# Reworking the decay kernel's tile-total reduction, its transpose through PSUM, and the fused mask step on the Vector engine

A Trainium2 kernel in raw Bass, reviewed for correctness before it was run.

## The reference

~~~python
import numpy as np
import jax
import jax.numpy as jnp
def _softmax(x, axis=-1):
    return jax.nn.softmax(x, axis=axis)
def _gelu(x):
    return jax.nn.gelu(x, approximate=True)
def _silu(x):
    return jax.nn.silu(x)
def _sigmoid(x):
    return jax.nn.sigmoid(x)
def _layernorm(x, axis=-1, eps=1e-05):
    m = jnp.mean(x, axis=axis, keepdims=True)
    v = jnp.var(x, axis=axis, keepdims=True)
    return (x - m) / jnp.sqrt(v + eps)
def _scatter_add(tgt, idx, src, axis=0):
    return tgt.at[idx].add(src)
def _segment_sum(src, seg, n):
    return jax.ops.segment_sum(src, seg, n)
kernel_name = 'mk_adj_preln_d1_adj_r2_474416'
def setup_inputs(seed: int=0):
    np.random.seed(seed)
    _w = jnp.asarray
    def _rec_inputs():
        import jax
        import jax.numpy as jnp
        _gk = jax.random.key(seed)
        x = -9.806e-05 + 1 * jax.random.normal(jax.random.fold_in(_gk, 1), (4096, 64), jnp.float32)
        _a = jax.random.bernoulli(jax.random.fold_in(_gk, 2), 0.00390625, (4096, 4096))
        _af = _a.astype(jnp.float32)
        adj = _af
        return (x, adj)
    x, adj = _rec_inputs()
    def _L0_gnn_setup():
        import jax, jax.numpy as jnp
        import numpy as np
        N, D_IN, D_OUT = (4096, 64, 64)
        MAX_NEIGH = 100
        DECAY = 0.5
        key = jax.random.key(seed)
        k1, k2, k3, k4 = jax.random.split(key, 4)
        stdv = 1.0 / np.sqrt(D_OUT)
        inputs = {'input': jax.random.normal(k1, (N, D_IN), dtype=jnp.float32), 'adj': jax.random.randint(k2, (N, N), 0, 2).astype(jnp.float32), 'weight': jax.random.uniform(k3, (D_IN, D_OUT), minval=-stdv, maxval=stdv, dtype=jnp.float32), 'bias': jax.random.uniform(k4, (D_OUT,), minval=-stdv, maxval=stdv, dtype=jnp.float32)}
        return inputs
    _L0_gnn_all = _L0_gnn_setup()
    _L0_gnn_in = {k: v for k, v in _L0_gnn_all.items() if k in ('weight', 'bias')}
    del _L0_gnn_all
    return {'x': x, 'adj': adj, 'L0_gnn_weight': _L0_gnn_in['weight'], 'L0_gnn_bias': _L0_gnn_in['bias']}
def reference(x, adj, L0_gnn_weight, L0_gnn_bias):
    import jax
    import jax.numpy as jnp
    def _L0_gnn_ref(input, adj, weight, bias):
        import jax, jax.numpy as jnp
        import numpy as np
        N, D_IN, D_OUT = (4096, 64, 64)
        MAX_NEIGH = 100
        DECAY = 0.5
        support = input @ weight
        mask = (adj != 0).astype(support.dtype)
        rank = jnp.cumsum(mask, axis=1)
        deg = rank[:, -1:]
        k = jnp.minimum(deg, float(MAX_NEIGH))
        pos = rank - (deg - k)
        w = mask * jnp.where(pos > 0, DECAY ** (k - pos), 0.0)
        out = w @ support + bias
        return out
    h = jnp.maximum(_layernorm(x, axis=-1), 0.0)
    x = x + _L0_gnn_ref(h, adj, L0_gnn_weight, L0_gnn_bias)
    return x
_drawn_inputs = setup_inputs
def setup_inputs(seed=0):
    import zlib
    import numpy as np
    out = dict(_drawn_inputs(seed))
    spreads = {}
    factors = {}
    for name, (base, spread) in spreads.items():
        noise = np.random.default_rng([zlib.crc32(name.encode()), seed]).standard_normal(out[name].shape)
        drawn = base * np.exp(spread * noise) if base else spread * noise
        out[name] = jnp.asarray(drawn.astype(out[name].dtype))
    for name, factor in factors.items():
        out[name] = (out[name] * factor).astype(out[name].dtype)
    return out
~~~

## The kernel before

This version passed the check below.

~~~python
import concourse.bass as bass
from concourse import mybir
from contextlib import ExitStack
def gnn_decay_kernel(nc, x, adj, weight, bias, out):
    fp32 = mybir.dt.float32
    bf16 = mybir.dt.bfloat16
    i16 = mybir.dt.int16
    ALU = mybir.AluOpType
    ACT = mybir.ActivationFunctionType
    AX = mybir.AxisListType
    N, D = x.shape
    P = 128
    T = N // P
    NT = N // P
    GT = 4
    NG = NT // GT
    NC = GT
    LAG = T // 2
    AHEAD = 3
    MAX_NEIGH = 100
    STEP = 128.0
    OWN = 128 * STEP
    FUSED = (2, 7)
    SCALE = 2.0 ** (127 - MAX_NEIGH)
    EPS = 1e-5
    LEVELS = T.bit_length() - 1
    RND = 4
    RT = T // RND
    ROUNDS = range(RND - 1, -1, -1)
    adj_t = adj.rearrange("(q n) j -> n q j", n=NT)
    out_p = out.rearrange("(q m k) d -> m q k d", m=NT // 2, k=2)
    ctx = ExitStack()
    with ctx:
        def sb(name, shape, dt):
            return ctx.enter_context(nc.sbuf_tensor(name, shape, dt))
        def pb(name, shape, dt):
            return ctx.enter_context(nc.psum_tensor(name, shape, dt))
        def sem(name):
            return ctx.enter_context(nc.semaphore(name))
        adj_f = sb("adj_f", [P, GT, N], fp32)
        masks = sb("masks", [P, 2, GT, N], bf16)
        part_sums = [sb(f"part_sums{l}", [P, 2 * P, T >> (l + 1)], bf16) for l in range(LEVELS - 1)]
        totals = sb("totals", [P, 2, GT, P], bf16)
        totals_t = sb("totals_t", [P, 2, GT, P], bf16)
        w_t = sb("w_t", [P, NC, 2, P], bf16)
        support = sb("support", [P, T, 3, D], bf16)
        bias_b = sb("bias_b", [P, D], fp32)
        sum_a = sb("sum_a", [P, 2, D], fp32)
        sum_b = sb("sum_b", [P, 2, D], fp32)
        x_sb = sb("x_sb", [P, T, D], fp32)
        xb = x_sb
        cen = sb("cen", [P, T, D], fp32)
        h = cen
        h_t = sb("h_t", [P, T // 2, P], fp32)
        rest = sb("rest", [P, T, D], fp32)
        sq = rest
        row_sum = sb("row_sum", [P, T], fp32)
        mean = sb("mean", [P, T], fp32)
        sq_sum = sb("sq_sum", [P, T], fp32)
        var_eps = sb("var_eps", [P, T], fp32)
        std, rough, newton_a, newton_b = (sb(n, [P, T], fp32) for n in ("std", "rough", "newton_a", "newton_b"))
        rstd = sb("rstd", [P, T], fp32)
        w2 = sb("w2", [P, P], fp32)
        ident_f = sb("ident_f", [P, P], fp32)
        ident = sb("ident", [P, P], bf16)
        diag_past = sb("diag_past", [P, P], bf16)
        behind = sb("behind", [P, P], bf16)
        ones = sb("ones", [P, P], bf16)
        offset = sb("offset", [P, P], bf16)
        chain = [pb(f"chain{c}", [P, 512], fp32) for c in range(NC)]
        acc = pb("acc", [P, 2, 2, 512], fp32)
        def support_ps(n):
            return (chain[2], chain[3], acc[:, 1, 0, :], acc[:, 1, 1, :])[n]
        x_loaded = sem("x_loaded")
        bias_loaded = sem("bias_loaded")
        weight_loaded = sem("weight_loaded")
        adj_loaded = [sem(f"adj_loaded{k}") for k in range(GT)]
        zeroed = sem("zeroed")
        w2_zeroed = sem("w2_zeroed")
        consts_ready = sem("consts_ready")
        ln_step = sem("ln_step")
        sum_ready = sem("sum_ready")
        mean_ready = sem("mean_ready")
        cen_ready = sem("cen_ready")
        sq_ready = sem("sq_ready")
        std_ready = sem("std_ready")
        h_ready = sem("h_ready")
        h_turned = sem("h_turned")
        h_t_ready = sem("h_t_ready")
        support_ps_ready = sem("support_ps_ready")
        high_ready = sem("high_ready")
        rest_ready = sem("rest_ready")
        low_ready = sem("low_ready")
        middle_ready = sem("middle_ready")
        mask_ready = sem("mask_ready")
        halved = sem("halved")
        fused = sem("fused")
        totals_ready = sem("totals_ready")
        totals_turned = sem("totals_turned")
        totals_t_ready = sem("totals_t_ready")
        chain_ready = [sem(f"chain_ready{c}") for c in range(NC)]
        w_ready = [sem(f"w_ready{c}") for c in range(NC)]
        pair_ready = sem("pair_ready")
        low_added = sem("low_added")
        middle_added = sem("middle_added")
        xb_ready = sem("xb_ready")
        rows_done = sem("rows_done")
        stored = sem("stored")
        block = ctx.enter_context(nc.Block())
        @block.sync
        def _(sp):
            sp.dma_start(x_sb[:, :, :], x.rearrange("(p t) d -> p t d", t=T)).then_inc(x_loaded, 16)
            for k in range(GT):
                sp.dma_start(adj_f[:, k, :], adj_t[k]).then_inc(adj_loaded[k], 16)
            with sp.Fori(1, NG) as g:
                for k in range(GT):
                    sp.wait_ge(mask_ready, GT * g + (k + 1 - GT))
                    sp.dma_start(adj_f[:, k, :], adj_t[GT * g + k]).then_inc(adj_loaded[k], 16)
            with sp.Fori(0, 2 * NG) as q:
                sp.wait_ge(rows_done, q + 1)
                sp.dma_start(out_p[q], xb[:, bass.ds(2 * q, 2), :]).then_inc(stored, 16)
            sp.wait_ge(stored, 16 * 2 * NG)
        @block.gpsimd
        def _(pool):
            nc.gpsimd.memset(w2[:, :], 0.0).then_inc(w2_zeroed, 1)
            nc.gpsimd.memset(ident_f[:, :], 0.0).then_inc(zeroed, 1)
            nc.gpsimd.memset(ident[:, :], 0.0).then_inc(zeroed, 1)
            nc.gpsimd.memset(diag_past[:, :], 0.0).then_inc(zeroed, 1)
            nc.gpsimd.memset(behind[:, :], -STEP / OWN).then_inc(zeroed, 1)
            nc.gpsimd.memset(ones[:, :], 1.0).then_inc(consts_ready, 1)
            nc.gpsimd.memset(offset[:, :], -(OWN - MAX_NEIGH * STEP) / P).then_inc(consts_ready, 1)
            pool.wait_ge(zeroed, 4)
            for m, value in ((ident_f, 1.0), (ident, 1.0), (diag_past, -(OWN + STEP) / OWN)):
                nc.gpsimd.affine_select(out=m[:, :], in_=m[:, :], compare_op=ALU.not_equal, fill=value, base=0,
                                        pattern=[[-1, P]], channel_multiplier=1).then_inc(consts_ready, 1)
            nc.gpsimd.affine_select(out=behind[:, :], in_=behind[:, :], compare_op=ALU.is_gt, fill=0.0, base=0,
                                    pattern=[[-1, P]], channel_multiplier=1).then_inc(consts_ready, 1)
            pool.wait_ge(mean_ready, 1)
            nc.gpsimd.tensor_tensor(cen[:, :, :], x_sb[:, :, :], mean[:, :].unsqueeze(2).to_broadcast([P, T, D]),
                                    ALU.subtract).then_inc(cen_ready, 1)
            pool.wait_ge(ln_step, 7)
            pool.wait_ge(cen_ready, 1)
            for r in ROUNDS:
                ts = slice(r * RT, (r + 1) * RT)
                nc.gpsimd.tensor_tensor(h[:, ts, :], cen[:, ts, :],
                                        rstd[:, ts].unsqueeze(2).to_broadcast([P, RT, D]),
                                        ALU.mult).then_inc(h_ready, 1)
            for n, r in enumerate(ROUNDS):
                ts = slice(r * RT, (r + 1) * RT)
                if n:
                    pool.wait_ge(rest_ready, n + 1)
                    nc.gpsimd.tensor_copy(support[:, ts, 1, :], rest[:, ts, :]).then_inc(middle_ready, 1)
                pool.wait_ge(middle_ready, n + 1)
                nc.gpsimd.tensor_tensor(support[:, ts, 2, :], rest[:, ts, :], support[:, ts, 1, :],
                                        ALU.subtract).then_inc(low_ready, 1)
            pool.wait_ge(bias_loaded, 16)
            nc.gpsimd.tensor_tensor(xb[:, :, :], x_sb[:, :, :],
                                    bias_b[:, :].unsqueeze(1).to_broadcast([P, NT, D]),
                                    ALU.add).then_inc(xb_ready, 1)
        @block.scalar
        def _(act):
            act.wait_ge(w2_zeroed, 1)
            act.dma_start(w2[0:D, 0:D], weight).then_inc(weight_loaded, 16)
            act.dma_start(w2[D:2 * D, D:2 * D], weight).then_inc(weight_loaded, 16)
            act.dma_start(bias_b[:, :], bias.rearrange("(a d) -> a d", a=1).to_broadcast([P, D]))\
               .then_inc(bias_loaded, 16)
            act.wait_ge(cen_ready, 1)
            nc.scalar.activation(sq[:, :, :], cen[:, :, :], ACT.Square).then_inc(sq_ready, 1)
            act.wait_ge(ln_step, 2)
            nc.scalar.activation(std[:, :], var_eps[:, :], ACT.Sqrt).then_inc(std_ready, 1)
            def turn_h(n):
                r = ROUNDS[n]
                act.wait_ge(h_turned, n + 1)
                nc.scalar.activation(h_t[:, 4 * r:4 * r + 4, :],
                                     acc[:, 1, n % 2, :].rearrange("p (a b) -> p a b", a=4),
                                     ACT.Relu).then_inc(h_t_ready, 1)
            def high_part(n):
                r = ROUNDS[n]
                act.wait_ge(support_ps_ready, n + 1)
                nc.scalar.activation(support[:, r * RT:(r + 1) * RT, 0, :],
                                     support_ps(n).rearrange("p (t d) -> p t d", d=D),
                                     ACT.Copy, scale=SCALE).then_inc(high_ready, 1)
            def middle_part(n):
                ts = slice(ROUNDS[n] * RT, (ROUNDS[n] + 1) * RT)
                act.wait_ge(rest_ready, n + 1)
                nc.scalar.activation(support[:, ts, 1, :], rest[:, ts, :], ACT.Copy).then_inc(middle_ready, 1)
            def turn_out(v, i):
                b, p = i // 2 % 2, i % 2
                act.wait_ge(totals_turned, 4 * v + (i + 1))
                nc.scalar.activation(totals_t[:, b, 2 * p:2 * p + 2, :],
                                     acc[:, b, p, 6 * D:6 * D + P].bitcast(bf16).rearrange("p (k i) -> p k i", k=2),
                                     ACT.Copy).then_inc(totals_t_ready, 1)
            def weigh(c, n, slot):
                act.wait_ge(chain_ready[c], n + 1)
                nc.scalar.activation(w_t[:, c, slot, :].bitcast(i16), chain[c][:, :P],
                                     ACT.Relu).then_inc(w_ready[c], 1)
            def phase(v, i, first, last):
                for n in range(LAG):
                    if n == LAG - AHEAD + 1 and i + 1 < 2 * NG:
                        turn_out(v, i + 1)
                    for c in range(NC):
                        m = LAG * (i - c // 2) + n
                        if not (first and c >= 2) and not (last and c < 2):
                            weigh(c, 4 * LAG * v + m, m % 2)
            for n in range(RND):
                turn_h(n)
                if n:
                    high_part(n - 1)
            middle_part(0)
            turn_out(0, 0)
            high_part(RND - 1)
            phase(0, 0, True, False)
            for i in (1, 2, 3):
                phase(0, i, False, False)
            with act.Fori(0, NG // 2 - 2) as v:
                for i in (4, 5, 6, 7):
                    phase(v, i, False, False)
            for i in range(2 * NG - 4, 2 * NG + 1):
                phase(0, i, False, i == 2 * NG)
        @block.vector
        def _(dve):
            dve.wait_ge(x_loaded, 16)
            nc.vector.reduce_sum(row_sum[:, :], x_sb[:, :, :], AX.X).then_inc(sum_ready, 1)
            dve.wait_ge(sum_ready, 1)
            nc.vector.tensor_scalar(mean[:, :], row_sum[:, :], 1.0 / D, None, ALU.mult).then_inc(mean_ready, 1)
            def mask(v, i, h2):
                b, k, g = i // 2 % 2, i % 2 * 2 + h2, i // 2
                dve.wait_ge(adj_loaded[k], 32 * v + 16 * (g + 1))
                if g >= 2:
                    dve.wait_ge(chain_ready[k], 2 * T * v + T * (g - 1))
                nc.vector.tensor_scalar(masks[:, b, k, :], adj_f[:, k, :], 0.0, OWN,
                                        ALU.not_equal, ALU.mult).then_inc(mask_ready, 1)
            def tiles(i):
                b, p = i // 2 % 2, i % 2
                return masks[:, b, 2 * p:2 * p + 2, :].rearrange("q k (p t) -> q (k p) t", t=T)
            def halve(v, i, l):
                b, p = i // 2 % 2, i % 2
                half = T >> (l + 1)
                if l:
                    dve.wait_ge(halved, 4 * (LEVELS - 1) * v + ((LEVELS - 1) * i + l))
                    src = part_sums[l - 1]
                else:
                    dve.wait_ge(mask_ready, 8 * v + 2 * (i + 1))
                    src = tiles(i)
                if half == 1 and i >= 4:
                    dve.wait_ge(rows_done, 4 * v + (i - 3))
                if half > 1:
                    nc.vector.tensor_tensor(part_sums[l][:, :, :], src[:, :, 0:half], src[:, :, half:2 * half],
                                            ALU.add).then_inc(halved, 1)
                else:
                    nc.vector.tensor_tensor(totals[:, b, 2 * p:2 * p + 2, :].rearrange("q k p -> q (k p)"),
                                            src[:, :, 0], src[:, :, 1], ALU.add).then_inc(totals_ready, 1)
            def fuse(i, steps):
                m = tiles(i)
                nc.vector.scalar_tensor_tensor(out=m[:, :, 0:steps], in0=m[:, :, 1:steps + 1],
                                               scalar=-(OWN + STEP) / OWN, in1=m[:, :, 0:steps], op0=ALU.mult,
                                               op1=ALU.add).then_inc(fused, 1)
            def combine(v, i, part):
                b, p = i // 2 % 2, i % 2
                ps = acc[:, b, p, 0:6 * D].rearrange("q (k s d) -> q k s d", k=2, s=3)
                rows = xb[:, bass.ds(8 * v + 2 * i, 2), :]
                if part == 0:
                    dve.wait_ge(pair_ready, 4 * v + (i + 1))
                    nc.vector.tensor_tensor(sum_a[:, :, :], ps[:, :, 2, :], rows, ALU.add).then_inc(low_added, 1)
                if part == 1:
                    dve.wait_ge(low_added, 4 * v + (i + 1))
                    nc.vector.tensor_tensor(sum_b[:, :, :], ps[:, :, 1, :], sum_a[:, :, :],
                                            ALU.add).then_inc(middle_added, 1)
                if part == 2:
                    dve.wait_ge(middle_added, 4 * v + (i + 1))
                    nc.vector.tensor_tensor(rows, ps[:, :, 0, :], sum_b[:, :, :], ALU.add).then_inc(rows_done, 1)
            def rest_part(n):
                ts = slice(ROUNDS[n] * RT, (ROUNDS[n] + 1) * RT)
                dve.wait_ge(high_ready, n + 1)
                nc.vector.scalar_tensor_tensor(
                    out=rest[:, ts, :], in0=support_ps(n).rearrange("p (t d) -> p t d", d=D), scalar=SCALE,
                    in1=support[:, ts, 0, :], op0=ALU.mult, op1=ALU.subtract).then_inc(rest_ready, 1)
            def rstd_rows():
                dve.wait_ge(sq_ready, 1)
                nc.vector.reduce_sum(sq_sum[:, :], sq[:, :, :], AX.X).then_inc(ln_step, 1)
                dve.wait_ge(ln_step, 1)
                nc.vector.tensor_scalar(var_eps[:, :], sq_sum[:, :], 1.0 / D, EPS, ALU.mult, ALU.add)\
                    .then_inc(ln_step, 1)
                dve.wait_ge(std_ready, 1)
                nc.vector.reciprocal(rough[:, :], std[:, :]).then_inc(ln_step, 1)
                dve.wait_ge(ln_step, 3)
                nc.vector.tensor_tensor(newton_a[:, :], rough[:, :], rough[:, :], ALU.mult).then_inc(ln_step, 1)
                dve.wait_ge(ln_step, 4)
                nc.vector.tensor_tensor(newton_b[:, :], newton_a[:, :], var_eps[:, :], ALU.mult).then_inc(ln_step, 1)
                dve.wait_ge(ln_step, 5)
                nc.vector.tensor_scalar(newton_a[:, :], newton_b[:, :], -0.5, 1.5, ALU.mult, ALU.add)\
                    .then_inc(ln_step, 1)
                dve.wait_ge(ln_step, 6)
                nc.vector.tensor_tensor(rstd[:, :], newton_a[:, :], rough[:, :], ALU.mult).then_inc(ln_step, 1)
            mask(0, 0, 0)
            rstd_rows()
            mask(0, 0, 1)
            for l in range(LEVELS):
                halve(0, 0, l)
                if l == 2:
                    rest_part(0)
            rest_part(1)
            def pair(v, i):
                mask(v, i, 0)
                mask(v, i, 1)
                for l in range(LEVELS):
                    halve(v, i, l)
                    if i >= 4 and l == 1:
                        fuse(i, FUSED[1])
                    if i >= 4 and l in (0, 2, 3):
                        combine(v, i - 4, (0, 2, 3).index(l))
            pair(0, 1)
            rest_part(2)
            rest_part(3)
            fuse(0, FUSED[0])
            fuse(1, FUSED[1])
            for i in (2, 3):
                pair(0, i)
                fuse(i, FUSED[1])
            dve.wait_ge(xb_ready, 1)
            with dve.Fori(0, NG // 2 - 1) as v:
                for i in (4, 5, 6, 7):
                    pair(v, i)
            for i in range(4):
                for part in range(3):
                    combine(NG // 2 - 1, i, part)
        @block.tensor
        def _(pe):
            pe.wait_ge(consts_ready, 5)
            def turn_h(n):
                pe.wait_ge(h_ready, n + 1)
                if n >= 2:
                    pe.wait_ge(h_t_ready, n - 1)
                for q in range(4):
                    t = ROUNDS[n] * RT + 2 * q
                    last = nc.tensor.transpose(acc[:, 1, n % 2, q * P:(q + 1) * P],
                                               h[:, t:t + 2, :].rearrange("p t d -> p (t d)"), ident_f[:, :])
                last.then_inc(h_turned, 1)
            def make_support(n):
                pe.wait_ge(h_t_ready, n + 1)
                for q in range(4):
                    last = nc.tensor.matmul(support_ps(n)[:, q * P:(q + 1) * P], h_t[:, 4 * ROUNDS[n] + q, :],
                                            w2[:, :], start=True, stop=True)
                last.then_inc(support_ps_ready, 1)
            pe.wait_ge(weight_loaded, 32)
            for n in range(RND):
                turn_h(n)
                if n:
                    make_support(n - 1)
            def turn_totals(u, j, p):
                q = 2 * j + p
                pe.wait_ge(totals_ready, 4 * u + (q + 1))
                for k in (2 * p, 2 * p + 1):
                    at = 6 * D + k % 2 * P // 2
                    last = nc.tensor.transpose(acc[:, j % 2, p, at:at + P // 2].bitcast(bf16), totals[:, j % 2, k, :],
                                               ident[:, :])
                last.then_inc(totals_turned, 1)
            def columns(b, c, s):
                return masks[:, b, c, :].rearrange("q (p t) -> q p t", t=T)[:, :, T - 1 - s]
            def count(u, j, c, s):
                b = j % 2
                steps = FUSED[not (isinstance(u, int) and u == 0 and j == 0 and c < 2)]
                if s == 0:
                    pe.wait_ge(totals_t_ready, 4 * u + (2 * j + c // 2 + 1))
                if not (isinstance(u, int) and u == 0 and j == 0 and s == 0):
                    pe.wait_ge(w_ready[c], 2 * T * u + (T * j + s))
                if s == T - steps:
                    pe.wait_ge(fused, 4 * u + (2 * j + c // 2 + 1))
                if s == 0:
                    nc.tensor.matmul(chain[c][:, :P], behind[:, :], totals_t[:, b, c, :],
                                     start=True, stop=False, skip_group_check=True)
                    nc.tensor.matmul(chain[c][:, :P], offset[:, :], ones[:, :],
                                     start=False, stop=False, skip_group_check=True)
                elif s < T - steps:
                    nc.tensor.matmul(chain[c][:, :P], columns(b, c, s - 1), diag_past[:, :],
                                     start=False, stop=False, skip_group_check=True)
                nc.tensor.matmul(chain[c][:, :P], columns(b, c, s), ident[:, :],
                                 start=False, stop=True, skip_group_check=True).then_inc(chain_ready[c], 1)
            def product(b, c, s):
                at = c % 2 * 3 * D
                mm = nc.tensor.matmul(acc[:, b, c // 2, at:at + 3 * D], w_t[:, c, s % 2, :],
                                      support[:, T - 1 - s, :, :].rearrange("p s d -> p (s d)"),
                                      start=(s == 0 and c % 2 == 0), stop=(s == T - 1), skip_group_check=True)
                if s == T - 1 and c % 2:
                    mm.then_inc(pair_ready, 1)
            def beat(u, j, c, s, first):
                count(u, j, c, s)
                if s:
                    if first and c < 2 and (s - 1) % RT == 0:
                        pe.wait_ge(low_ready, (s - 1) // RT + 1)
                    product(j % 2, c, s - 1)
                elif not first:
                    product(1 - j % 2, c, T - 1)
            def group(u, j, first, after):
                for s in range(T):
                    if s == LAG - AHEAD:
                        turn_totals(u, j, 1)
                    if s == T - AHEAD and after:
                        turn_totals(u, j + 1, 0)
                    for c in (0, 1):
                        beat(u, j, c, s, first)
                    for c in (2, 3):
                        if s >= LAG:
                            beat(u, j, c, s - LAG, first)
                        elif not first:
                            beat(u, j - 1, c, s + T - LAG, False)
            turn_totals(0, 0, 0)
            make_support(RND - 1)
            group(0, 0, True, True)
            with pe.Fori(0, NG // 2 - 1) as u:
                for j in (1, 2):
                    group(u, j, False, True)
            group(0, NG - 1, False, False)
            for c in (0, 1):
                pe.wait_ge(w_ready[c], NG * T)
                product(1, c, T - 1)
            for s in range(T - LAG, T):
                for c in (2, 3):
                    beat(0, NG - 1, c, s, False)
            for c in (2, 3):
                pe.wait_ge(w_ready[c], NG * T)
                product(1, c, T - 1)
_INS = ["x", "adj", "L0_gnn_weight", "L0_gnn_bias"]
def kernel(**inputs):
    import numpy as np
    import concourse.bacc as bacc
    from concourse import mybir as mb
    from concourse.bass_utils import run_bass_kernel_spmd
    nc = bacc.Bacc("TRN2", target_bir_lowering=False, num_devices=1)
    arrays, args = {}, []
    for name in _INS:
        a = np.ascontiguousarray(inputs[name])
        arrays[f"in_{name}"] = a
        args.append(nc.dram_tensor(f"in_{name}", a.shape, mb.dt.from_np(a.dtype), kind="ExternalInput").ap())
    shape = inputs["x"].shape
    args.append(nc.dram_tensor("out_0", shape, mb.dt.float32, kind="ExternalOutput").ap())
    gnn_decay_kernel(nc, *args)
    r = run_bass_kernel_spmd(nc, [arrays], core_ids=[0])
    return r.results[0]["out_0"]
~~~

## The change

The Vector engine's halving tree now stops at two partial sums per tile. The Tensor engine finishes the job: two accumulating matmuls against the identity add the two partials and transpose the result in one go. The turned totals land in fp32 in the columns of the bank that the products use later, so the bf16 view at the end of the bank goes away. The fused mask update is split into a `tensor_scalar` into a small buffer and a `tensor_tensor` add, both of which have faster Vector modes, and the steps of `combine` are spread over the shorter tree.

~~~diff
--- before.py
+++ after.py
@@ -22,9 +22,10 @@
     OWN = 128 * STEP
     FUSED = (2, 7)
     SCALE = 2.0 ** (127 - MAX_NEIGH)
     EPS = 1e-5
-    LEVELS = T.bit_length() - 1
+    SUMS = 2
+    LEVELS = (T // SUMS).bit_length() - 1
     RND = 4
     RT = T // RND
     ROUNDS = range(RND - 1, -1, -1)
     adj_t = adj.rearrange("(q n) j -> n q j", n=NT)
@@ -39,10 +40,11 @@
             return ctx.enter_context(nc.semaphore(name))
         adj_f = sb("adj_f", [P, GT, N], fp32)
         masks = sb("masks", [P, 2, GT, N], bf16)
         part_sums = [sb(f"part_sums{l}", [P, 2 * P, T >> (l + 1)], bf16) for l in range(LEVELS - 1)]
-        totals = sb("totals", [P, 2, GT, P], bf16)
+        sums = sb("sums", [P, 2, GT, P, SUMS], bf16)
         totals_t = sb("totals_t", [P, 2, GT, P], bf16)
+        scaled = sb("scaled", [P, 2 * P, FUSED[1]], bf16)
         w_t = sb("w_t", [P, NC, 2, P], bf16)
         support = sb("support", [P, T, 3, D], bf16)
         bias_b = sb("bias_b", [P, D], fp32)
         sum_a = sb("sum_a", [P, 2, D], fp32)
@@ -93,10 +95,11 @@
         low_ready = sem("low_ready")
         middle_ready = sem("middle_ready")
         mask_ready = sem("mask_ready")
         halved = sem("halved")
+        scaled_ready = sem("scaled_ready")
         fused = sem("fused")
-        totals_ready = sem("totals_ready")
+        sums_ready = sem("sums_ready")
         totals_turned = sem("totals_turned")
         totals_t_ready = sem("totals_t_ready")
         chain_ready = [sem(f"chain_ready{c}") for c in range(NC)]
         w_ready = [sem(f"w_ready{c}") for c in range(NC)]
@@ -187,9 +190,9 @@
             def turn_out(v, i):
                 b, p = i // 2 % 2, i % 2
                 act.wait_ge(totals_turned, 4 * v + (i + 1))
                 nc.scalar.activation(totals_t[:, b, 2 * p:2 * p + 2, :],
-                                     acc[:, b, p, 6 * D:6 * D + P].bitcast(bf16).rearrange("p (k i) -> p k i", k=2),
+                                     acc[:, b, p, 0:2 * P].rearrange("p (k i) -> p k i", k=2),
                                      ACT.Copy).then_inc(totals_t_ready, 1)
             def weigh(c, n, slot):
                 act.wait_ge(chain_ready[c], n + 1)
                 nc.scalar.activation(w_t[:, c, slot, :].bitcast(i16), chain[c][:, :P],
@@ -241,21 +244,25 @@
                     src = part_sums[l - 1]
                 else:
                     dve.wait_ge(mask_ready, 8 * v + 2 * (i + 1))
                     src = tiles(i)
-                if half == 1 and i >= 4:
+                if half == SUMS and i >= 4:
                     dve.wait_ge(rows_done, 4 * v + (i - 3))
-                if half > 1:
+                if half > SUMS:
                     nc.vector.tensor_tensor(part_sums[l][:, :, :], src[:, :, 0:half], src[:, :, half:2 * half],
                                             ALU.add).then_inc(halved, 1)
                 else:
-                    nc.vector.tensor_tensor(totals[:, b, 2 * p:2 * p + 2, :].rearrange("q k p -> q (k p)"),
-                                            src[:, :, 0], src[:, :, 1], ALU.add).then_inc(totals_ready, 1)
-            def fuse(i, steps):
+                    nc.vector.tensor_tensor(sums[:, b, 2 * p:2 * p + 2, :, :].rearrange("q k p s -> q (k p) s"),
+                                            src[:, :, 0:half], src[:, :, half:2 * half],
+                                            ALU.add).then_inc(sums_ready, 1)
+            def scale(v, i, steps):
+                nc.vector.tensor_scalar(scaled[:, :, 0:steps], tiles(i)[:, :, 1:steps + 1], -(OWN + STEP) / OWN, None,
+                                        ALU.mult).then_inc(scaled_ready, 1)
+            def fuse(v, i, steps):
                 m = tiles(i)
-                nc.vector.scalar_tensor_tensor(out=m[:, :, 0:steps], in0=m[:, :, 1:steps + 1],
-                                               scalar=-(OWN + STEP) / OWN, in1=m[:, :, 0:steps], op0=ALU.mult,
-                                               op1=ALU.add).then_inc(fused, 1)
+                dve.wait_ge(scaled_ready, 4 * v + (i + 1))
+                nc.vector.tensor_tensor(m[:, :, 0:steps], m[:, :, 0:steps], scaled[:, :, 0:steps],
+                                        ALU.add).then_inc(fused, 1)
             def combine(v, i, part):
                 b, p = i // 2 % 2, i % 2
                 ps = acc[:, b, p, 0:6 * D].rearrange("q (k s d) -> q k s d", k=2, s=3)
                 rows = xb[:, bass.ds(8 * v + 2 * i, 2), :]
@@ -304,20 +311,26 @@
                 mask(v, i, 0)
                 mask(v, i, 1)
                 for l in range(LEVELS):
                     halve(v, i, l)
+                    if i >= 4 and l == 0:
+                        combine(v, i - 4, 0)
                     if i >= 4 and l == 1:
-                        fuse(i, FUSED[1])
-                    if i >= 4 and l in (0, 2, 3):
-                        combine(v, i - 4, (0, 2, 3).index(l))
+                        scale(v, i, FUSED[1])
+                        combine(v, i - 4, 1)
+                    if i >= 4 and l == 2:
+                        fuse(v, i, FUSED[1])
+                        combine(v, i - 4, 2)
             pair(0, 1)
             rest_part(2)
             rest_part(3)
-            fuse(0, FUSED[0])
-            fuse(1, FUSED[1])
+            for i in (0, 1):
+                scale(0, i, FUSED[i])
+                fuse(0, i, FUSED[i])
             for i in (2, 3):
                 pair(0, i)
-                fuse(i, FUSED[1])
+                scale(0, i, FUSED[1])
+                fuse(0, i, FUSED[1])
             dve.wait_ge(xb_ready, 1)
             with dve.Fori(0, NG // 2 - 1) as v:
                 for i in (4, 5, 6, 7):
                     pair(v, i)
@@ -348,13 +361,15 @@
                 if n:
                     make_support(n - 1)
             def turn_totals(u, j, p):
                 q = 2 * j + p
-                pe.wait_ge(totals_ready, 4 * u + (q + 1))
+                pe.wait_ge(sums_ready, 4 * u + (q + 1))
                 for k in (2 * p, 2 * p + 1):
-                    at = 6 * D + k % 2 * P // 2
-                    last = nc.tensor.transpose(acc[:, j % 2, p, at:at + P // 2].bitcast(bf16), totals[:, j % 2, k, :],
-                                               ident[:, :])
+                    at = k % 2 * P
+                    for n in range(SUMS):
+                        last = nc.tensor.matmul(acc[:, j % 2, p, at:at + P], sums[:, j % 2, k, :, n], ident[:, :],
+                                                start=(k % 2 == 0 and n == 0), stop=(n == SUMS - 1),
+                                                skip_group_check=True)
                 last.then_inc(totals_turned, 1)
             def columns(b, c, s):
                 return masks[:, b, c, :].rearrange("q (p t) -> q p t", t=T)[:, :, T - 1 - s]
             def count(u, j, c, s):
~~~

## The check

The check is the build for the chip, then a run in the instruction-level simulator with its race detector on. The run must end, and the outputs must be finite and agree with the reference within bounds. The ways it can end:

A. it passes
B. a data race: two accesses to the same memory (SBUF, PSUM or DRAM) that nothing orders, a PSUM bank conflict among them
C. a semaphore race: a wait that different increments can meet, or an increment or clear that is not ordered with a wait and can change what the wait sees
D. deadlock or hang: instructions wait on each other for ever, whether the build finds the cycle, the simulator stops, or the run times out
E. NaN or inf turns up in an output or on the way
F. wrong values: finite, but they differ from the reference by more than the check allows
G. a read of memory that was never written or still holds another tile's data, or an access out of bounds
H. the build refuses the kernel: no space, an operand or instruction that the hardware rules do not allow, or a check of the builder such as low-precision accumulation
I. the chip stops the program with an error

## The review, before the run

**PSUM banks of `acc` (highest risk).** The turned totals move from columns 384..511 to 0..255, on top of the product sums in 0..383. Two orders are needed.
- Old sums must be read before `turn_totals` overwrites them. The last `halve` level waits `rows_done, 4 * v + (i - 3)`, so all three parts of `combine` for pair i-4 are complete before `sums_ready`, which `turn_totals` awaits. Pair i-4 uses the same `(b, p)` bank.
- `turn_out` must read before new products arrive. `count` waits `totals_t_ready` at s == 0, and the first `product` into that bank follows at s == 1.

At s == 13, `turn_totals(u, j, 1)` writes bank (j%2, 1). The lagging c = 2, 3 products are in the other parity. Group j-2 left this bank at step 16 of group j-1. At s == 29, bank ((j+1)%2, 0) was left at s == 0 of the same group. Safe.

For j = 1 the banks held `support_ps(2)` and `support_ps(3)`. `rest_part(2)` and `rest_part(3)` precede `pair(0, 2)` on the Vector engine, so `sums_ready` 3 and 4 cover them.

**Written bits.** `start` is set only for the even k with n == 0. By the Trainium skill's PSUM page this clears the bits of the whole 2 KiB bank. The odd k's first matmul therefore overwrites columns 128..255 and its second adds. `product` already uses this idiom for odd c. Its own start at c even, s == 0 clears the totals' bits. No other group is open in the bank.

**Tree shapes.** `LEVELS` = 4, with halves 16, 8, 4, 2. `part_sums` has widths 16, 8, 4. The last level reads 0:2 and 2:4 of width 4 into `sums`. The merge "q k p s -> q (k p) s" has strides 256 and 2, which merge cleanly.

**Counts.**
- `halved`: three per pair, and the wait is 12v + 3i + l. Correct.
- `scaled_ready`: four before the loop, then four per trip; the wait is 4v + i + 1. Correct.
- `fused` and `sums_ready`: one per pair, 16 in all. The last wait is `turn_totals(0, 7, 1)` at 16.
- `combine` parts 0, 1, 2 now run at l = 0, 1, 2, so `rows_done` is raised before l = 3 waits for it. No cycle.

**Start-up.** `rest_part(0)` still runs at l == 2. `turn_totals(0, 0, 0)` needs only `high_part(0)`, which the Scalar engine reaches earlier. `make_support(3)` then releases `high_part(3)`, `rest_part(3)` and the first fuses. No deadlock.

**`scaled` and `masks`.** `fuse` waits for `scaled_ready`, which closes both the read of `scaled` and the overwrite of mask columns that `scale` has read. The Tensor engine reads columns below `steps` only after `fused`. `FUSED[0]` = 2 matches `count` for j = 0, c < 2.

**Least trusted place.** In the prelude, `scale(0, 1, 7)` overwrites `scaled` right after `fuse(0, 0, 2)` read it, with no wait between. This is write-after-read on one in-order engine. The skill's VectorE page reports stale data for read-after-write, and the later instruction here cannot write ahead of the earlier one's reads. Every later reuse has waits between. It matters only if the detector is stricter than the engine.

**`sums` reuse.** The same `rows_done` wait implies that the Tensor engine finished pair i-4, including its read of `sums`. Safe.

**Numerics.** Partials are at most 16·2^14, totals at most 32·2^14, and -16512 = -(2^14 + 2^7) fits bf16's eight significant bits. Fused values are 0, 16384, -16512 and -128. All are exact.

**Space.** SBUF adds up to 206,976 bytes per partition, 4,608 more than before, against about 212,992 usable by the skill's SBUF page. PSUM stays at eight banks. No reference to `totals` or `totals_ready` remains, and operands are bf16 with bf16 into fp32.

Chances: A 87%, B 5%, C 1%, D 1%, E 1%, F 2%, G 1%, H 2%, I 0%.
Forecast: A.

## The result

The version failed with a data race.

~~~text
RaceCondition: Single-core race (core 0)
WRITE(scaled) without proper synchronization with prior op READ(scaled) which is DVE instruction #27, but this WRITE is only synchronized with DVE instructions through #26.
Prior Instruction I-1991 : DVE TensorTensor wait:S[scaled_ready]>=1 out=[dt.bfloat16@masks_set:[[32768, 128], [32, 256], [1, 2]]] in=[dt.bfloat16@masks_set:[[32768, 128], [32, 256], [1, 2]], dt.bfloat16@scaled_set:[[1792, 128], [7, 256], [1, 2]]] op=AluOpType.add  update:S[fused]++1
Current Instruction I-1992 : DVE TensorScalarPtr out=[dt.bfloat16@scaled_set:[[1792, 128], [1, 1792]]] in=[dt.bfloat16@masks_set+8193:[[32768, 128], [32, 256], [1, 7]], -1.0078125] op0=AluOpType.mult reverse0=False op1=AluOpType.bypass reverse1=False apply_transpose=False is_tensor_scalar_addr=False is_scalar_tensor_tensor=False is_tensor_tensor_scan=False negate_second_output=False  update:S[scaled_ready]++1
~~~

## The repair

A later version passed the same check. Against the failing version:

~~~diff
--- before.py
+++ after.py
@@ -14,13 +14,13 @@
     NT = N // P
     GT = 4
     NG = NT // GT
-    NC = GT
+    CHAINS = GT
     LAG = T // 2
-    AHEAD = 3
+    AHEAD = 2
     MAX_NEIGH = 100
     STEP = 128.0
     OWN = 128 * STEP
-    FUSED = (2, 7)
+    FUSED = (2, 10)
     SCALE = 2.0 ** (127 - MAX_NEIGH)
     EPS = 1e-5
     SUMS = 2
@@ -44,7 +44,7 @@
         sums = sb("sums", [P, 2, GT, P, SUMS], bf16)
         totals_t = sb("totals_t", [P, 2, GT, P], bf16)
         scaled = sb("scaled", [P, 2 * P, FUSED[1]], bf16)
-        w_t = sb("w_t", [P, NC, 2, P], bf16)
+        w_t = sb("w_t", [P, CHAINS, 2, P], bf16)
         support = sb("support", [P, T, 3, D], bf16)
         bias_b = sb("bias_b", [P, D], fp32)
         sum_a = sb("sum_a", [P, 2, D], fp32)
@@ -69,7 +69,7 @@
         behind = sb("behind", [P, P], bf16)
         ones = sb("ones", [P, P], bf16)
         offset = sb("offset", [P, P], bf16)
-        chain = [pb(f"chain{c}", [P, 512], fp32) for c in range(NC)]
+        chain = [pb(f"chain{c}", [P, 512], fp32) for c in range(CHAINS)]
         acc = pb("acc", [P, 2, 2, 512], fp32)
         def support_ps(n):
             return (chain[2], chain[3], acc[:, 1, 0, :], acc[:, 1, 1, :])[n]
@@ -101,8 +101,8 @@
         sums_ready = sem("sums_ready")
         totals_turned = sem("totals_turned")
         totals_t_ready = sem("totals_t_ready")
-        chain_ready = [sem(f"chain_ready{c}") for c in range(NC)]
-        w_ready = [sem(f"w_ready{c}") for c in range(NC)]
+        chain_ready = [sem(f"chain_ready{c}") for c in range(CHAINS)]
+        w_ready = [sem(f"w_ready{c}") for c in range(CHAINS)]
         pair_ready = sem("pair_ready")
         low_added = sem("low_added")
         middle_added = sem("middle_added")
@@ -201,7 +201,7 @@
                 for n in range(LAG):
                     if n == LAG - AHEAD + 1 and i + 1 < 2 * NG:
                         turn_out(v, i + 1)
-                    for c in range(NC):
+                    for c in range(CHAINS):
                         m = LAG * (i - c // 2) + n
                         if not (first and c >= 2) and not (last and c < 2):
                             weigh(c, 4 * LAG * v + m, m % 2)
@@ -255,6 +255,8 @@
                                             src[:, :, 0:half], src[:, :, half:2 * half],
                                             ALU.add).then_inc(sums_ready, 1)
             def scale(v, i, steps):
+                if not (isinstance(v, int) and v == 0 and i == 0):
+                    dve.wait_ge(fused, 4 * v + i)
                 nc.vector.tensor_scalar(scaled[:, :, 0:steps], tiles(i)[:, :, 1:steps + 1], -(OWN + STEP) / OWN, None,
                                         ALU.mult).then_inc(scaled_ready, 1)
             def fuse(v, i, steps):
@@ -339,7 +341,7 @@
                     combine(NG // 2 - 1, i, part)
         @block.tensor
         def _(pe):
-            pe.wait_ge(consts_ready, 5)
+            pe.wait_ge(consts_ready, 6)
             def turn_h(n):
                 pe.wait_ge(h_ready, n + 1)
                 if n >= 2:
~~~

## Which parts matter

Each of these was run through the same check:

- only the part of the repair at lines 23 to 23 (from `FUSED = (2, 7)`) of the failing version: failed with a data race, as before
- only the part of the repair at lines 258 to 342 (from `nc.vector.tensor_scalar(scaled[:, :, 0:steps], tiles(i)[:, :, 1:steps `) of the failing version: passed the check

## Why

The change replaced one in-place `scalar_tensor_tensor` with two instructions and a temporary. `scale` writes `scaled`, then `fuse` reads it. There is one `scaled` buffer for all pairs. `fuse` has `dve.wait_ge(scaled_ready, 4 * v + (i + 1))`, so each write is ordered before its read. `scale` has no wait, so neither helper orders a read before the next write.

The fault appears in the prelude loop:

`for i in (0, 1):` / `scale(0, i, FUSED[i])` / `fuse(0, i, FUSED[i])`

This issues `scale(0, 0, 2)`, `fuse(0, 0, 2)`, `scale(0, 1, 7)`, `fuse(0, 1, 7)` back to back.

The Vector instructions can be counted from the start:
- two for the row sum and mean, which are 1 and 2;
- `mask(0, 0, 0)`, which is 3;
- seven in `rstd_rows`, which are 4 to 10;
- `mask(0, 0, 1)`, which is 11;
- four halvings with `rest_part(0)` among them, which are 12 to 16;
- `rest_part(1)`, which is 17;
- two masks and four halvings in `pair(0, 1)`, which are 18 to 23;
- `rest_part(2)` and `rest_part(3)`, which are 24 and 25.

So `scale(0, 0, 2)` is 26, `fuse(0, 0, 2)` is 27 and `scale(0, 1, 7)` is 28. The message names READ #27 and says the write is synchronized only through #26.

The 26 comes from the wait shown on the prior instruction, `S[scaled_ready]>=1`. That wait proved `scale(0, 0, 2)` complete. No Vector wait between #27 and #28 covered #27. The operands agree:
- The prior instruction reads `[[1792, 128], [7, 256], [1, 2]]` of `scaled`, which is two steps.
- The current one writes all 256 × 7 = 1792 elements.
- It reads masks at 8193 = 2 · 4096 + 1, which is `tiles(1)` from step 1.

Later reuses have a Vector wait in between. For example, the l = 1 halving of the next pair waits on `halved`, which an instruction after the previous `fuse` raises. By the same reading these would not be reported. No run isolates them.

The repair adds `dve.wait_ge(fused, 4 * v + i)` in `scale`. `fused` rises once per pair, so this value means every earlier `fuse` has finished. For `scale(0, 1, 7)` it asks for one, which `fuse(0, 0, 2)` gives. That instruction precedes the waiter in Vector order, so no cycle arises. The first pair has nothing to wait for and is exempt. This is a real order between read and write, not a way round the check.

The runs bear this out in part:
- `FUSED = (2, 10)` alone failed as before.
- The part at lines 258 to 342 alone passed. It needed neither `AHEAD = 2`, nor the new `FUSED`, nor the renaming of `NC` to `CHAINS`.

That passing part also contains `pe.wait_ge(consts_ready, 6)`, and no run separates the two edits. The conflict the message reports is on `scaled`, between two Vector instructions. The earlier kernel passed with the wait at 5 and the same constants. So the `fused` wait is very likely the cure. Six increments of `consts_ready` exist, which makes 6 the complete count. The `fused` wait by itself is not run.

## On a chip

The evidence does not settle whether a chip would give wrong values here. The Trainium skill, in "VectorE: DVE Perf Modes", measures stale data for a read after a write between consecutive Vector instructions with no semaphore, and says that an instruction which is not held can start before the earlier one has finished. It reports no case of a write overtaking an earlier instruction's reads, so harm from this write-after-read is neither shown nor excluded.

## The review in hindsight

The review found the exact pair of instructions, called it the "Least trusted place", and still forecast A with 5% on B. The unsupported step was: "the later instruction here cannot write ahead of the earlier one's reads." It was followed by "It matters only if the detector is stricter than the engine." The first was assumed, since the page it cites gives no result for write-after-read. The second was the very question the check asks, and it was left open and then priced as unlikely.

The code held a test for it. Other single buffers the Vector engine reuses, such as `newton_a`, `part_sums`, `sum_a` and `sum_b`, have a semaphore wait between the last read and the next write, through `ln_step`, `halved`, `low_added` or `middle_added`. The earlier pass therefore gave no evidence that the detector accepts program order alone on the Vector engine, and the prelude `scale` was the one Vector reuse that relied on it. The review's own note that "Every later reuse has waits between" should have raised the odds of B.

Its checks of banks, counts and shapes fit the runs: nothing there had to change in the part that passed.

## What to carry to other kernels

When one instruction is split in two through a single temporary, order both directions: the read after the write, and the next write after the last read. The race detector here did not take program order on the Vector engine as an order between this read and the next write; it counted the Vector instructions that a semaphore wait had proved complete. Check the prologue separately from the loop, because there the same helpers can run back to back without the waits that other work puts between them.
